# Dense item loads sent straight into xT, with the output bias moved into the layer-3 product and the bias set-up reworked to match

A Trainium2 kernel in raw Bass, reviewed for correctness before it was run.

## The reference

~~~python
import numpy as np
import jax
import jax.numpy as jnp
def _softmax(x, axis=-1):
    return jax.nn.softmax(x, axis=axis)
def _gelu(x):
    return jax.nn.gelu(x, approximate=True)
def _silu(x):
    return jax.nn.silu(x)
def _sigmoid(x):
    return jax.nn.sigmoid(x)
def _layernorm(x, axis=-1, eps=1e-05):
    m = jnp.mean(x, axis=axis, keepdims=True)
    v = jnp.var(x, axis=axis, keepdims=True)
    return (x - m) / jnp.sqrt(v + eps)
def _scatter_add(tgt, idx, src, axis=0):
    return tgt.at[idx].add(src)
def _segment_sum(src, seg, n):
    return jax.ops.segment_sum(src, seg, n)
kernel_name = 'mk_gnn_resnorm_d1_gnn_r64_60270e'
def setup_inputs(seed: int=0):
    np.random.seed(seed)
    _w = jnp.asarray
    def _rec_inputs():
        import jax
        import jax.numpy as jnp
        _gk = jax.random.key(seed)
        x = -0.000202 + 1 * jax.random.normal(jax.random.fold_in(_gk, 1), (50000, 128), jnp.float32)
        src = jax.random.randint(jax.random.fold_in(_gk, 2), (12500,), 0, 50000, jnp.int32)
        dst = jnp.minimum((50000 * jax.random.uniform(jax.random.fold_in(_gk, 3), (12500,)) ** 2.0).astype(jnp.int32), 49999)
        _o = jnp.argsort(dst, stable=True)
        src = src[_o]
        dst = dst[_o]
        edge_attr_128 = -5.16925e-05 + 1.00005 * jax.random.normal(jax.random.fold_in(_gk, 11), (12500, 128), jnp.float32)
        return (x, src, dst, edge_attr_128)
    x, src, dst, edge_attr_128 = _rec_inputs()
    def _L0_gnn_setup():
        import jax, jax.numpy as jnp
        import numpy as np
        N_NODES = 50000
        N_EDGES = 12500
        X_DIM = 128
        HID = 128
        IN_CH = X_DIM + HID
        OUT_CH = 128
        key = jax.random.key(seed)
        ks = jax.random.split(key, 10)
        x = jax.random.normal(ks[0], (N_NODES, X_DIM), dtype=jnp.float32)
        edge_index = jax.random.randint(ks[1], (2, N_EDGES), 0, N_NODES, dtype=jnp.int64)
        edge_attr = jax.random.normal(ks[2], (N_EDGES, HID), dtype=jnp.float32)
        def lin(k, fan_in, fan_out):
            k1, k2 = jax.random.split(k)
            bound = 1.0 / np.sqrt(fan_in)
            W = jax.random.uniform(k1, (fan_in, fan_out), minval=-bound, maxval=bound, dtype=jnp.float32)
            b = jax.random.uniform(k2, (fan_out,), minval=-bound, maxval=bound, dtype=jnp.float32)
            return (W, b)
        W0, b0 = lin(ks[3], IN_CH, HID)
        W2, b2 = lin(ks[4], HID, HID)
        W3, b3 = lin(ks[5], HID, OUT_CH)
        return {'x': x, 'edge_index': edge_index, 'edge_attr': edge_attr, 'W0': W0, 'b0': b0, 'W2': W2, 'b2': b2, 'W3': W3, 'b3': b3}
    _L0_gnn_all = _L0_gnn_setup()
    _L0_gnn_in = {k: v for k, v in _L0_gnn_all.items() if k in ('W0', 'b0', 'W2', 'b2', 'W3', 'b3')}
    del _L0_gnn_all
    return {'x': x, 'src': src, 'dst': dst, 'edge_attr_128': edge_attr_128, 'L0_gnn_W0': _L0_gnn_in['W0'], 'L0_gnn_b0': _L0_gnn_in['b0'], 'L0_gnn_W2': _L0_gnn_in['W2'], 'L0_gnn_b2': _L0_gnn_in['b2'], 'L0_gnn_W3': _L0_gnn_in['W3'], 'L0_gnn_b3': _L0_gnn_in['b3']}
def reference(x, src, dst, edge_attr_128, L0_gnn_W0, L0_gnn_b0, L0_gnn_W2, L0_gnn_b2, L0_gnn_W3, L0_gnn_b3):
    import jax
    import jax.numpy as jnp
    def _L0_gnn_ref(x, edge_index, edge_attr, W0, b0, W2, b2, W3, b3):
        import jax, jax.numpy as jnp
        import numpy as np
        N_NODES = 50000
        N_EDGES = 12500
        X_DIM = 128
        HID = 128
        IN_CH = X_DIM + HID
        OUT_CH = 128
        edge_sum = jax.ops.segment_sum(edge_attr, edge_index[0], num_segments=x.shape[0])
        inputs = jnp.concatenate([x, edge_sum], axis=1)
        h = jax.nn.elu(inputs @ W0 + b0)
        h = jax.nn.elu(h @ W2 + b2)
        out = h @ W3 + b3
        return out
    edge_index = jnp.stack([src, dst])
    x = _layernorm(x + _L0_gnn_ref(x, edge_index, edge_attr_128, L0_gnn_W0, L0_gnn_b0, L0_gnn_W2, L0_gnn_b2, L0_gnn_W3, L0_gnn_b3), axis=-1)
    return x
_drawn_inputs = setup_inputs
def setup_inputs(seed=0):
    import zlib
    import numpy as np
    out = dict(_drawn_inputs(seed))
    spreads = {}
    factors = {'L0_gnn_b0': 5.114}
    for name, (base, spread) in spreads.items():
        noise = np.random.default_rng([zlib.crc32(name.encode()), seed]).standard_normal(out[name].shape)
        drawn = base * np.exp(spread * noise) if base else spread * noise
        out[name] = jnp.asarray(drawn.astype(out[name].dtype))
    for name, factor in factors.items():
        out[name] = (out[name] * factor).astype(out[name].dtype)
    return out
~~~

## The kernel before

This version passed the check below.

Parts that the change does not touch are left out, as marked.

~~~python
from contextlib import ExitStack
import concourse.bass as bass
from concourse import mybir
ALU = mybir.AluOpType
ACT = mybir.ActivationFunctionType
AX_X = mybir.AxisListType.X
F32 = mybir.dt.float32
BF16 = mybir.dt.bfloat16
I32 = mybir.dt.int32
P = 128
J = 4
EPS = 1e-5
SKIP = 65536.0
ID_BITS = 14
KEY_MASK = 65535
SIGN = 31
TOP = 2 ** 30
PAD = 2.0 ** 127
def gnn_resnorm(nc, x, src, attr, W0, b0, W2, b2, W3, b3, x_items, key_rows, out):
    N, F = x.shape
    E = src.shape[0]
    SRC_ROWS = 125
    SRC_COLS = E // SRC_ROWS
    assert F == P and E == SRC_ROWS * SRC_COLS and SRC_COLS <= P
    assert N < KEY_MASK - 1024 and N < SKIP and E <= 2 ** ID_BITS and E < P * P
    EC = -(-E // P)
    ROWS = J * P
    ND = -(-N // ROWS)
    NE = -(-EC // J)
    LAST = ND + NE
    NI = LAST + 1
    SLOTS = 4
    SUM_SLOTS = 5
    AHEAD = 3
    LOG = 7
    def distances(k, low, high):
        return [1 << b for b in reversed(range(k)) if low <= b < high]
    first = sum(([("flip", k - 1, 0)] * (k > 1) + [("compare", k, d) for d in distances(k, 0, LOG)]
                 for k in range(1, LOG + 1)), [])
    GROUPS = [first[n:n + 7] for n in range(0, len(first), 7)]
    TURNED_FROM = len(GROUPS)
# ... lines 42 to 44 left out
    DONE = [1]
    for group in GROUPS:
        DONE.append(DONE[-1] + sum(2 if op[0] == "compare" else 1 for op in group))
    NET_AT = [1]
    for group in GROUPS:
        NET_AT.append((NET_AT[-1] + len(group)) % 2)
    SORT_AT = 1
    KEY_AT = SORT_AT + len(GROUPS)
    SUM_LEAD = 3
    SUMS = {ND - SUM_LEAD + g: g for g in range(NE)}
    END_AT = max(SUMS) + 2
    STEPS_END = NI + 5
    FUSED_FROM = 3
    assert KEY_AT + 2 < min(SUMS) and END_AT <= LAST
    with ExitStack() as ctx:
        def sb(name, shape, dt=F32):
            return ctx.enter_context(nc.sbuf_tensor(name, shape, dt))
        def psum(name):
            return ctx.enter_context(nc.psum_tensor(name, [P, J * P], F32))
        def sem(name):
            return ctx.enter_context(nc.semaphore(name))
        xT_ps = psum("xT_ps")
        l1_ps = psum("l1_ps")
        l2_ps = psum("l2_ps")
        z_ps = [psum(f"z_ps{k}") for k in range(2)]
        sum_ps = [psum(f"sum_ps{k}") for k in range(2)]
        turn_ps = psum("turn_ps")
        w0x = sb("w0x", [P, P])
        w0e = sb("w0e", [P, P])
        w2 = sb("w2", [P, P])
        w3 = sb("w3", [P, P])
        w3c = sb("w3c", [P, P])
        b_in = sb("b_in", [P, 3])
        w3_sum = sb("w3_sum", [P, 1])
        w3_mean = sb("w3_mean", [P, 1])
        minus_one = sb("minus_one", [P, 1])
        bias_x = sb("bias_x", [P, 1])
        bias1 = sb("bias1", [P, 1])
        neg_bias1 = sb("neg_bias1", [P, 1])
        bias2 = sb("bias2", [P, 1])
        neg_bias2 = sb("neg_bias2", [P, 1])
        bias_rest = sb("bias_rest", [P, 2])
        bias_low = sb("bias_low", [P, 2], BF16)
        bias_parts = sb("bias_parts", [P, 2, 3])
        bias_rows = sb("bias_rows", [P, 2, P], BF16)
        ones_row = sb("ones_row", [P, J * P], BF16)
        eps = sb("eps", [P, 1])
        diff_i = sb("diff_i", [P, P], I32)
        diff = sb("diff", [P, P])
        prow_i = sb("prow_i", [P, 1], I32)
        prow_f = sb("prow_f", [P, 1])
        ident = sb("ident", [P, P])
        center = sb("center", [P, P])
        zeros = sb("zeros", [P, P])
        next_row = sb("next_row", [P, P])
        first_row = sb("first_row", [P, P])
# ... lines 101 to 127 left out
        end_mask = sb("end_mask", [P, EC])
        keyB = sb("keyB", [P, SLOTS, ROWS])
        same = sb("same", [P, 2 * J, P])
        attr_edge = sb("attr_edge", [P, EC, P])
        x_edge = sb("x_edge", [P, EC, P])
        x_end = sb("x_end", [P, P])
        sumT = sb("sumT", [P, SUM_SLOTS, ROWS])
        end_parts = sb("end_parts", [P, EC, 2])
        tails = sb("tails", [P, EC])
        lastT = sb("lastT", [P, EC])
        last_sum = sb("last_sum", [P, P])
        end_sumT = sb("end_sumT", [P, EC])
        x_sb = sb("x_sb", [P, SLOTS, J * P])
        xT = sb("xT", [P, SLOTS, J * P])
        e1 = sb("e1", [P, 2, J * P])
        e2 = sb("e2", [P, 2, J * P])
        h1 = sb("h1", [P, 2, J * P])
        h2 = sb("h2", [P, 2, J * P])
        sq = sb("sq", [P, J, P])
        ssq = sb("ssq", [P, 2, J])
        seed = sb("seed", [P, 2, J])
        newton = sb("newton", [P, 2, J])
        rstd = sb("rstd", [P, 2, J])
        o_sb = sb("o_sb", [P, SLOTS, J * P])
        weights_loaded = sem("weights_loaded")
        src_loaded = sem("src_loaded")
        consts_made = sem("consts_made")
        dve_chain = sem("dve_chain")
        setup_mm = sem("setup_mm")
        b3_ready = sem("b3_ready")
        biases_ready = sem("biases_ready")
        net_done = sem("net_done")
# ... lines 160 to 179 left out
        x_end_loaded = sem("x_end_loaded")
        xT_ps_ready = sem("xT_ps_ready")
        xT_ready = sem("xT_ready")
        l1_ready = sem("l1_ready")
        exp1_ready = sem("exp1_ready")
# ... lines 185 to 189 left out
        h2_ready = sem("h2_ready")
        z_ready = sem("z_ready")
        ssq_ready = sem("ssq_ready")
        log_ready = sem("log_ready")
# ... lines 194 to 199 left out
        x_got = [sem(f"x_got{k}") for k in range(SLOTS)]
        x_loaded = [sem(f"x_loaded{k}") for k in range(SLOTS)]
        stored = [sem(f"stored{k}") for k in range(SLOTS)]
        scattered = [sem(f"scattered{k}") for k in range(SLOTS)]
        DENSE_ON = [len(range(k, ND, SLOTS)) for k in range(SLOTS)]
        def at_least(eng, semaphore, value):
            if value > 0:
                eng.wait_ge(semaphore, value)
        def group_cols(g):
            return min(J, EC - J * g)
        def got(g):
            return 16 * sum(group_cols(k) for k in range(g % SLOTS, g + 1, SLOTS))
        def is_dense(c):
            return c < ND
        def item_in(c):
            return 0 <= c < NI
        def blocks(c):
            return J if is_dense(c) else 1 if c == LAST else group_cols(c - ND)
        def scatters(c):
            return 16 * sum(blocks(k) for k in range(ND, c + 1) if k % SLOTS == c % SLOTS)
        def rows(c):
            return EC if c == LAST else P
        def cols(c):
            return blocks(c) * rows(c)
        def fused(s, layer):
            if s < KEY_AT:
                return FUSED_FROM <= s
            return layer == 2 and s % 2 == 0 and is_dense(s - 2)
        def run(parts, beside):
            beside = list(beside)
            for part in parts:
                part()
                if beside:
                    beside.pop(0)()
            for part in beside:
                part()
        block = ctx.enter_context(nc.Block())
        @block.sync
        def _(sp):
            sp.dma_start(src_i[0:SRC_ROWS, :], src.rearrange("(p c) -> p c", p=SRC_ROWS)).then_inc(src_loaded, 16)
            sp.dma_start(w3[:], W3[:, :]).then_inc(weights_loaded, 16)
            sp.dma_start(w0x[:], W0[0:P, :]).then_inc(weights_loaded, 16)
            sp.dma_start(w2[:], W2[:, :]).then_inc(weights_loaded, 16)
            for k, b in enumerate((b0, b2, b3)):
                sp.dma_start(b_in[:, k:k + 1], b.rearrange("(p a) -> p a", a=1)).then_inc(weights_loaded, 16)
            sp.dma_start(w0e[:], W0[P:2 * P, :]).then_inc(weights_loaded, 16)
            def rows_of(ap, c):
                first = N - ROWS if c == ND - 1 else c * ROWS
                return ap[first:first + ROWS, :].rearrange("(p j) f -> p (j f)", p=P)
            def load(c):
                if not is_dense(c):
                    return
                k = c % SLOTS
                at_least(sp, xT_ready, c - SLOTS + 1)
                sp.dma_start(x_sb[:, k, :], x_items[c * P:(c + 1) * P, :]).then_inc(x_loaded[k], 16)
            def store(c):
                sp.wait_ge(o_ready, c + 1)
                if c == ND - 1:
                    sp.wait_ge(stored[(c - 1) % SLOTS], 16 * DENSE_ON[(c - 1) % SLOTS])
                sp.dma_start(rows_of(out, c), o_sb[:, c % SLOTS, :]).then_inc(stored[c % SLOTS], 16)
            def load_keys(g):
                k = g % SLOTS
                size = P * group_cols(g)
                at_least(sp, same_ready, J * (g - SLOTS + 1))
                sp.dma_start(keyB[:, k, 0:size],
                             key_rows[g * ROWS:g * ROWS + size].rearrange("(a e) -> a e", a=1).to_broadcast([P, size]))\
                    .then_inc(keyB_loaded[k], 16)
            for c in range(AHEAD):
                load(c)
            for c in range(STEPS_END):
                load(c + AHEAD)
                if 0 <= c - 4 < ND:
                    store(c - 4)
                if c == KEY_AT + 1:
                    sp.wait_ge(keyA_ready, 1)
                    sp.dma_start(key_rows.rearrange("(c e) -> c e", e=P), keyA[0:EC, :]).then_inc(keys_stored, 16)
                if c == KEY_AT + 3:
                    sp.wait_ge(keys_stored, 16)
                    for g in range(SLOTS):
                        load_keys(g)
                if c in SUMS and SUMS[c] + SLOTS < NE:
                    load_keys(SUMS[c] + SLOTS)
            for k in range(SLOTS):
                sp.wait_ge(stored[k], 16 * DENSE_ON[k])
        @block.gpsimd
        def _(pool):
# ... lines 286 to 290 left out
            def pace(half):
                first = KEY_AT - 1
                pool.wait_ge(o_ready, first + half * (ND - 6 - first) // (2 * NE))
            def gather(g):
                k = g % SLOTS
# ... lines 296 to 310 left out
            def scatter_out(c):
                k = c % SLOTS
                pool.wait_ge(o_ready, c + 1)
                if c == LAST:
                    nc.gpsimd.indirect_dma_start(
                        out=out[:, :], out_offset=bass.IndirectOffsetOnAxis(ap=end_i[0:EC, 1:2], axis=0),
                        in_=o_sb[0:EC, k, 0:P], in_offset=None, bounds_check=N - 1, oob_is_err=False,
                    ).then_inc(scattered[k], 16)
                    return
                for j in range(blocks(c)):
                    col = J * (c - ND) + j
                    nc.gpsimd.indirect_dma_start(
                        out=out[:, :], out_offset=bass.IndirectOffsetOnAxis(ap=target_i[:, col:col + 1], axis=0),
                        in_=o_sb[:, k, j * P:(j + 1) * P], in_offset=None, bounds_check=N - 1, oob_is_err=False,
                    ).then_inc(scattered[k], 16)
            pool.wait_ge(edge_ready, 1)
# ... lines 327 to 335 left out
            for k in range(SLOTS):
                pool.wait_ge(stored[k], 16 * DENSE_ON[k])
            for c in range(ND, NI):
                scatter_out(c)
            for c in range(NI - SLOTS, NI):
                pool.wait_ge(scattered[c % SLOTS], scatters(c))
        @block.tensor
        def _(pe):
            T = nc.tensor
            def small_products():
                pe.wait_ge(weights_loaded, 16 * 7)
                pe.wait_ge(b3_ready, 1)
                T.matmul(l1_ps[:, 0:1], w2[:], minus_one[:], start=True, stop=True)
                T.matmul(l2_ps[:, 0:1], center[:], b_in[:, 2:3], start=True, stop=False)
                T.matmul(l2_ps[:, 0:1], w3c[:], minus_one[:], start=False, stop=True).then_inc(setup_mm, 1)
                pe.wait_ge(b3_ready, 2)
                T.matmul(z_ps[0][:, 0:1], w0x[:], bias_x[:], start=True, stop=True).then_inc(setup_mm, 1)
            def turn_biases():
                pe.wait_ge(biases_ready, 2)
                for k in range(2):
                    mm = T.transpose(sum_ps[k][0:3, 0:P], bias_parts[:, k, :], ident[:])
                mm.then_inc(setup_mm, 1)
            def turn_net(n):
                pe.wait_ge(net_done, DONE[TURNED_FROM + n])
                T.transpose(turn_ps[:, (n % 2) * P:(n % 2 + 1) * P], net[:, NET_AT[TURNED_FROM + n], :], ident[:])\
                    .then_inc(net_turned, 1)
            def row_keys():
                pe.wait_ge(keyA_ready, 2)
                T.matmul(turn_ps[:, 3 * P:3 * P + 1], next_row[:], end_next[:], start=True, stop=True).then_inc(key_mm, 1)
                pe.wait_ge(key_ready, 1)
                T.matmul(sum_ps[0][:, 0:EC], first_row[:], key[:], start=True, stop=True)
                T.matmul(sum_ps[1][:, 0:EC], last_row[:], key[:], start=True, stop=True).then_inc(key_mm, 1)
            def turn_target():
                pe.wait_ge(target_known, 1)
                T.transpose(turn_ps[:, 2 * P:3 * P], target[:], ident[:]).then_inc(target_turned, 1)
            def sums(g):
                def one(j):
                    def do():
                        c = J * g + j
                        if j == 0:
                            pe.wait_ge(attr_got[g % SLOTS], got(g))
                            at_least(pe, sum_ready, g - 1)
                        pe.wait_ge(same_ready, c + 1)
                        T.matmul(sum_ps[g % 2][:, j * P:(j + 1) * P], attr_edge[:, c, :], same[:, c % (2 * J), :],
                                 start=True, stop=True).then_inc(same_free, 1)
                    return do
                if g == 0:
                    pe.wait_ge(ends_ready, 1)
                return [one(j) for j in range(group_cols(g))]
            def end_sums():
                pe.wait_ge(last_ready, 1)
                T.transpose(turn_ps[0:EC, 0:P], lastT[:], ident[:]).then_inc(last_turned, 1)
                pe.wait_ge(last_sum_ready, 1)
                T.matmul(turn_ps[:, P:P + EC], last_sum[0:EC, :], end_mask[0:EC, :], start=True, stop=True)\
                    .then_inc(end_sum_mm, 1)
            def add_bias(ps, k, n, done):
                T.matmul(ps, bias_rows[0:3, k, :], ones_row[0:3, 0:n], start=False, stop=True).then_inc(done, 1)
            def layer1(s, c):
                n = cols(c)
                pe.wait_ge(xT_ready, c + 1)
                at_least(pe, h1_ready, c)
                ps = l1_ps[:, 0:n]
                alone = is_dense(c) and not fused(s, 1)
                mm = T.matmul(ps, w0x[:], xT[:, c % SLOTS, 0:n], start=True, stop=alone)
                if alone:
                    mm.then_inc(l1_ready, 1)
                elif is_dense(c):
                    add_bias(ps, 0, n, l1_ready)
                elif c == LAST:
                    pe.wait_ge(end_sum_ready, 1)
                    T.matmul(ps, w0e[:], end_sumT[:, :], start=False, stop=True).then_inc(l1_ready, 1)
                else:
                    g = c - ND
                    pe.wait_ge(sum_ready, g + 1)
                    T.matmul(ps, w0e[:], sumT[:, g % SUM_SLOTS, 0:n], start=False, stop=True).then_inc(l1_ready, 1)
            def turn(c):
                q = rows(c)
                if c == LAST:
                    pe.wait_ge(x_end_loaded, 16)
                else:
                    pe.wait_ge(x_got[(c - ND) % SLOTS], got(c - ND))
                at_least(pe, xT_ready, c)
                for j in range(blocks(c)):
                    rows_in = x_end[0:q, :] if c == LAST else x_edge[:, J * (c - ND) + j, :]
                    mm = T.transpose(xT_ps[:, j * q:(j + 1) * q], rows_in, ident[0:q, 0:q])
                mm.then_inc(xT_ps_ready, 1)
            def layer2(s, c):
                n = cols(c)
                pe.wait_ge(h1_ready, c + 1)
                at_least(pe, h2_ready, c)
                mm = T.matmul(l2_ps[:, 0:n], w2[:], h1[:, c % 2, 0:n], start=True, stop=not fused(s, 2))
                if fused(s, 2):
                    add_bias(l2_ps[:, 0:n], 1, n, l2_ready)
                else:
                    mm.then_inc(l2_ready, 1)
            def layer3(c):
                q = rows(c)
                pe.wait_ge(h2_ready, c + 1)
                at_least(pe, o_ready, c - 1)
                for j in range(blocks(c)):
                    z = z_ps[c % 2][0:q, j * P:(j + 1) * P]
                    T.matmul(z, xT[:, c % SLOTS, j * q:(j + 1) * q], center[:], start=True, stop=False)
                    mm = T.matmul(z, h2[:, c % 2, j * q:(j + 1) * q], w3c[:], start=False, stop=True)
                mm.then_inc(z_ready, 1)
            small_products()
            for c in range(STEPS_END):
                if c == FUSED_FROM:
                    pe.wait_ge(biases_ready, 3)
                if c == END_AT:
                    end_sums()
                parts = []
                if item_in(c - 1):
                    parts.append(lambda: layer1(c, c - 1))
                if item_in(c) and not is_dense(c):
                    parts.append(lambda: turn(c))
                if item_in(c - 2):
                    parts.append(lambda: layer2(c, c - 2))
                if item_in(c - 3):
                    parts.append(lambda: layer3(c - 3))
                beside = []
                if c == 1:
                    beside = [turn_biases]
                elif SORT_AT + TURNED_FROM <= c <= KEY_AT:
                    beside = [lambda: None, lambda: turn_net(c - SORT_AT - TURNED_FROM)]
                elif c == KEY_AT + 1:
                    beside = [lambda: None, row_keys]
                elif c == KEY_AT + 2:
                    beside = [lambda: None, turn_target]
                elif c in SUMS:
                    beside = sums(SUMS[c])
                run(parts, beside)
        @block.scalar
        def _(act):
            A = nc.scalar
            def copy_sums(g):
                n = P * group_cols(g)
                act.wait_ge(same_free, J * g + group_cols(g))
                at_least(act, l1_ready, ND + g - SUM_SLOTS + 1 if g >= SUM_SLOTS else 0)
                at_least(act, parts_ready, g - SUM_SLOTS + 1)
                A.copy(sumT[:, g % SUM_SLOTS, 0:n], sum_ps[g % 2][:, 0:n]).then_inc(sum_ready, 1)
            def turned(c):
                n = cols(c)
                if is_dense(c):
                    act.wait_ge(x_loaded[c % SLOTS], 16 * (c // SLOTS + 1))
                    turned_x = x_sb[:, c % SLOTS, :]
                else:
                    act.wait_ge(xT_ps_ready, c - ND + 1)
                    turned_x = xT_ps[:, 0:n]
                at_least(act, z_ready, c - SLOTS + 1)
                A.activation(xT[:, c % SLOTS, 0:n], turned_x, ACT.Identity, bias=bias_x[:, 0:1]).then_inc(xT_ready, 1)
            def exp(c, ps, ready, bias, e, free, done):
                n = cols(c)
                act.wait_ge(ready, c + 1)
                at_least(act, free, c - 1)
                A.activation(e[:, c % 2, 0:n], ps[:, 0:n], ACT.Exp, bias=bias[:, 0:1]).then_inc(done, 1)
            def squares(c):
                q = rows(c)
                b = blocks(c)
                act.wait_ge(z_ready, c + 1)
                at_least(act, rstd_ready, c - 1)
                at_least(act, ssq_ready, c)
                for j in range(b):
                    t = A.activation(sq[0:q, j, :], z_ps[c % 2][0:q, j * P:(j + 1) * P], ACT.Square,
                                     scale=float(P) ** -0.5, accum_out=ssq[0:q, c % 2, j:j + 1])
                t.then_inc(ssq_ready, 1)
                act.wait_ge(ssq_ready, c + 1)
                A.activation(seed[0:q, c % 2, 0:b], ssq[0:q, c % 2, 0:b], ACT.Ln, bias=eps[0:q, 0:1]).then_inc(log_ready, 1)
                act.wait_ge(log_ready, c + 1)
                A.activation(seed[0:q, c % 2, 0:b], seed[0:q, c % 2, 0:b], ACT.Exp, scale=-0.5).then_inc(seed_ready, 1)
            A.preload_act_table_set("natural_log_exp_and_others")
            act.wait_ge(biases_ready, 1)
            for c in range(STEPS_END):
                parts = []
                if item_in(c - 1):
                    parts.append(lambda: exp(c - 1, l1_ps, l1_ready, minus_one if fused(c, 1) and is_dense(c - 1) else bias1, e1,
                                             h1_ready, exp1_ready))
                if item_in(c):
                    parts.append(lambda: turned(c))
                if item_in(c - 2):
                    parts.append(lambda: exp(c - 2, l2_ps, l2_ready, minus_one if fused(c, 2) else bias2, e2,
                                             h2_ready, exp2_ready))
                if item_in(c - 3):
                    parts.append(lambda: squares(c - 3))
                run(parts, [])
                if c in SUMS:
                    copy_sums(SUMS[c])
        @block.vector
        def _(dve):
            chain = [0]
            def link(ins):
                chain[0] += 1
                ins.then_inc(dve_chain, 1)
                dve.wait_ge(dve_chain, chain[0])
            V = nc.vector
            def constants():
                V.memset(zeros[:], 0.0)
                V.memset(minus_one[:], -1.0)
                V.memset(eps[:], EPS)
                V.memset(ones_row[:], 1.0)
                V.memset(net[:, 0, :], PAD)
                V.memset(dup[:], 0.0)
                dve.wait_ge(consts_made, 2)
                V.tensor_copy(prow_f[:], prow_i[:])
                link(V.tensor_copy(diff[:], diff_i[:]))
                V.tensor_scalar(ident[:], diff[:], 0.0, None, ALU.is_equal)
                link(V.tensor_scalar(center[:], diff[:], 0.0, -1.0 / P, ALU.is_equal, ALU.add))
            def row_constants():
                V.tensor_scalar(next_row[:], diff[:], 1.0, None, ALU.is_equal)
                V.tensor_scalar(first_row[:], zeros[:], prow_f[:, 0:1], 0.0, ALU.add, ALU.is_equal)
                V.tensor_scalar(last_row[:], zeros[:], prow_f[:, 0:1], float(P - 1), ALU.add, ALU.is_equal)
            def biases():
                dve.wait_ge(weights_loaded, 16 * 7)
                link(V.reduce_sum(w3_sum[:], w3[:], AX_X))
                link(V.tensor_scalar(w3_mean[:], w3_sum[:], 1.0 / P, None, ALU.mult))
                V.tensor_scalar(w3c[:], w3[:], w3_mean[:, 0:1], None, ALU.subtract).then_inc(b3_ready, 1)
                dve.wait_ge(setup_mm, 1)
                V.tensor_copy(bias_x[:], l2_ps[:, 0:1]).then_inc(b3_ready, 1)
                link(V.tensor_scalar(bias2[:], l1_ps[:, 0:1], b_in[:, 1:2], None, ALU.add))
                V.tensor_scalar(neg_bias2[:], bias2[:], -1.0, None, ALU.mult)
                dve.wait_ge(setup_mm, 2)
                link(V.tensor_tensor(bias1[:], b_in[:, 0:1], z_ps[0][:, 0:1], ALU.subtract))
                V.tensor_scalar(neg_bias1[:], bias1[:], -1.0, None, ALU.mult).then_inc(biases_ready, 1)
            def split_biases():
                V.tensor_scalar(bias_rest[:, 0:1], bias1[:], 1.0, None, ALU.add)
                link(V.tensor_scalar(bias_rest[:, 1:2], bias2[:], 1.0, None, ALU.add))
                for part in range(3):
                    link(V.tensor_copy(bias_low[:], bias_rest[:]))
                    if part < 2:
                        link(V.tensor_copy(bias_parts[:, :, part], bias_low[:]))
                        link(V.tensor_tensor(bias_rest[:], bias_rest[:], bias_parts[:, :, part], ALU.subtract))
                    else:
                        V.tensor_copy(bias_parts[:, :, part], bias_low[:]).then_inc(biases_ready, 1)
            def keep_biases():
                dve.wait_ge(setup_mm, 3)
                V.tensor_copy(bias_rows[0:3, 0, :], sum_ps[0][0:3, 0:P])
                V.tensor_copy(bias_rows[0:3, 1, :], sum_ps[1][0:3, 0:P]).then_inc(biases_ready, 1)
            def pack():
                dve.wait_ge(consts_made, 4)
                V.tensor_scalar(word_half[:], word_i[:], 1, None, ALU.logical_shift_right)
                V.tensor_scalar(flips[:, LOG, :], word_i[:], LOG - 1, SIGN, ALU.logical_shift_right, ALU.logical_shift_left)
                V.tensor_scalar(flips[:, LOG + 1, :], word_i[:], 1, SIGN, ALU.logical_shift_right, ALU.logical_shift_left)
                V.tensor_scalar(edge_id[0:SRC_ROWS, :], edge_id[0:SRC_ROWS, :], TOP, None, ALU.bitwise_or)
                dve.wait_ge(src_loaded, 16)
                link(V.tensor_scalar(src_high[0:SRC_ROWS, :], src_i[0:SRC_ROWS, :], ID_BITS, None, ALU.logical_shift_left))
                V.tensor_tensor(word_gray[:], word_i[:], word_half[:], ALU.bitwise_xor)
                link(V.tensor_tensor(net[0:SRC_ROWS, 0, 0:SRC_COLS].bitcast(I32), src_high[0:SRC_ROWS, :], edge_id[0:SRC_ROWS, :],
                                     ALU.bitwise_or))
                V.tensor_tensor(net[:, 1, :].bitcast(I32), net[:, 0, :].bitcast(I32), flips[:, LOG + 1, :], ALU.bitwise_xor)\
                    .then_inc(net_done, 1)
                for k in range(LOG):
                    last = V.tensor_scalar(flips[:, k, :], word_gray[:], k, SIGN, ALU.logical_shift_right, ALU.logical_shift_left)
                link(last)
            def sort_group(n):
                half = [NET_AT[n]]
                done = [DONE[n]]
                def one(m):
                    op, k, d = GROUPS[n][m]
                    to = net[:, 1 - half[0], :]
                    if m == 0 and n >= TURNED_FROM:
                        t = n - TURNED_FROM
                        dve.wait_ge(net_turned, t + 1)
                        words = turn_ps[:, (t % 2) * P:(t % 2 + 1) * P]
                    else:
                        dve.wait_ge(net_done, done[0])
                        words = net[:, half[0], :]
# ... lines 601 to 606 left out
                    elif op == "flip":
                        mask = flips[:, k if k < LOG else LOG if k == 2 * LOG - 1 else k - LOG, :]
                        V.tensor_tensor(to.bitcast(I32), words.bitcast(I32), mask, ALU.bitwise_xor).then_inc(net_done, 1)
                        done[0] += 1
                    else:
                        V.tensor_copy(to, words).then_inc(net_done, 1)
                        done[0] += 1
                    half[0] = 1 - half[0]
                def some(first, last):
                    def do():
                        for m in range(first, min(last, len(GROUPS[n]))):
                            one(m)
                    return do
                return [some(0, 2), some(2, 4), some(4, 6), some(6, 8)]
            def sorted_keys():
                dve.wait_ge(net_done, DONE[-1])
# ... lines 623 to 625 left out
                t = len(GROUPS) - TURNED_FROM
                words = turn_ps[:, (t % 2) * P:(t % 2) * P + EC].bitcast(I32)
                V.tensor_scalar(edge_i[:], words, 2 ** ID_BITS - 1, None, ALU.bitwise_and).then_inc(edge_ready, 1)
                link(V.tensor_scalar(key_i[:], words, ID_BITS, KEY_MASK, ALU.logical_shift_right, ALU.bitwise_and))
                V.tensor_scalar(x_i[:], key_i[:], N - 1, None, ALU.min).then_inc(x_i_ready, 1)
                V.tensor_copy(key[:], key_i[:]).then_inc(key_ready, 1)
# ... lines 632 to 635 left out
            def targets():
                dve.wait_ge(key_mm, 1)
                link(V.tensor_scalar(end_before[:], turn_ps[:, 3 * P:3 * P + 1], -1.0, None, ALU.add))
                link(V.scalar_tensor_tensor(out=dup[:, 1, :], in0=keyA[:], scalar=keyA[:, P - 1:P], in1=dup[:, 0, :],
                                            op0=ALU.is_equal, op1=ALU.max))
                V.tensor_tensor(end_dup[:], end_before[:], keyA[:, P - 1:P], ALU.is_equal)
                link(V.scalar_tensor_tensor(out=dup[:, 2, :], in0=keyA[:], scalar=end_before[:, 0:1], in1=dup[:, 1, :],
                                            op0=ALU.is_equal, op1=ALU.max))
                V.scalar_tensor_tensor(out=target[:], in0=dup[:, 2, :], scalar=SKIP, in1=keyA[:],
                                       op0=ALU.mult, op1=ALU.add).then_inc(target_known, 1)
                dve.wait_ge(key_mm, 2)
                V.tensor_copy(firsts[:], sum_ps[0][:, 0:EC])
                link(V.tensor_copy(ends[:], sum_ps[1][:, 0:EC]))
                V.scalar_tensor_tensor(out=end_target[:], in0=end_dup[:], scalar=SKIP, in1=keyA[:, P - 1:P],
                                       op0=ALU.mult, op1=ALU.add)
                V.tensor_tensor(goes_on[:, 1:EC], firsts[:, 1:EC], ends[:, 0:EC - 1], ALU.is_equal)
                V.tensor_tensor(stops[:, 1:EC], ends[:, 1:EC], ends[:, 0:EC - 1], ALU.not_equal)
                link(V.tensor_scalar(end_mask[:], ends[:], keyA[:, P - 1:P], None, ALU.is_equal))
                V.tensor_scalar(end_i[:, 0:1], keyA[:, P - 1:P], float(N - 1), None, ALU.min)
                V.tensor_tensor(goes_on[:, 1:EC], goes_on[:, 1:EC], stops[:, 1:EC], ALU.mult)
                V.tensor_copy(end_i[:, 1:2], end_target[:]).then_inc(ends_ready, 1)
            def keep_target():
                dve.wait_ge(target_turned, 1)
                V.tensor_copy(target_i[:], turn_ps[:, 2 * P:2 * P + EC]).then_inc(target_ready, 1)
            def masks(g):
                def one(j):
                    def do():
                        c = J * g + j
                        if j == 0:
                            dve.wait_ge(keyB_loaded[g % SLOTS], 16 * (g // SLOTS + 1))
                        at_least(dve, same_free, c + 1 - 2 * J)
                        V.tensor_scalar(same[:, c % (2 * J), :], keyB[:, g % SLOTS, P * j:P * j + P],
                                        key[:, c:c + 1], None, ALU.is_equal).then_inc(same_ready, 1)
                    return do
                return [one(j) for j in range(group_cols(g))]
            def keep_parts(g):
                b = group_cols(g)
# ... lines 673 to 675 left out
            def end_sums():
                dve.wait_ge(parts_ready, NE)
                V.tensor_copy(lastT[:, EC - 1:EC], end_parts[:, EC - 1:EC, 1])
                link(V.tensor_tensor(tails[:, 1:EC], end_parts[:, 1:EC, 0], goes_on[:, 1:EC], ALU.mult))
                V.tensor_tensor(lastT[:, 0:EC - 1], end_parts[:, 0:EC - 1, 1], tails[:, 1:EC], ALU.add).then_inc(last_ready, 1)
                dve.wait_ge(last_turned, 1)
                V.tensor_copy(last_sum[0:EC, :], turn_ps[0:EC, 0:P]).then_inc(last_sum_ready, 1)
                dve.wait_ge(end_sum_mm, 1)
                V.tensor_copy(end_sumT[:], turn_ps[:, P:P + EC]).then_inc(end_sum_ready, 1)
            def elu(add_first, c, ps, bias, neg_bias, e, exp_ready, min_ready, h, used, done):
                n = cols(c)
                dve.wait_ge(exp_ready, c + 1)
# ... lines 688 to 692 left out
                mins[min_ready] = mins.get(min_ready, 0) + 1
                V.tensor_scalar(e[:, c % 2, 0:n], e[:, c % 2, 0:n], 1.0, bias[:, 0:1], ALU.min, ALU.add).then_inc(min_ready, 1)
                dve.wait_ge(min_ready, mins[min_ready])
                at_least(dve, used, c - 1)
# ... lines 697 to 762 left out
_INS = ['x', 'src', 'edge_attr_128', 'L0_gnn_W0', 'L0_gnn_b0', 'L0_gnn_W2', 'L0_gnn_b2', 'L0_gnn_W3', 'L0_gnn_b3']
def kernel(**inputs):
# ... lines 765 to 770 left out
    for name in _INS:
        a = _np.ascontiguousarray(inputs[name])
        arrays[f"in_{name}_dram"] = a
        args.append(nc.dram_tensor(f"in_{name}_dram", a.shape, _mybir.dt.from_np(a.dtype), kind="ExternalInput").ap())
# ... lines 775 to 778 left out
    x_items = nc.dram_tensor("x_items_dram", turned.shape, _mybir.dt.from_np(turned.dtype), kind="ExternalInput").ap()
    columns = -(-inputs['src'].shape[0] // P)
    key_rows = nc.dram_tensor("key_rows_dram", (columns * P,), _mybir.dt.float32, kind="Internal").ap()
    out = nc.dram_tensor("out_0_dram", inputs['x'].shape, _mybir.dt.float32, kind="ExternalOutput").ap()
# ... lines 783 to 786 left out
~~~

## The change

The change removes the ScalarE pass that added `bias_x` to every dense item. The DMA now loads `x_items` directly into `xT`, and layer 1 uses the plain `b0`. The output bias is split into three bf16 parts, turned into rows, and added to `z_ps` by one short matmul that opens each layer-3 bank. ScalarE then copies only the gathered edge items, and layer 2 stops using the fused bias after the sort.

~~~diff
--- before.py
+++ after.py
@@ -82,11 +82,12 @@
         bias1 = sb("bias1", [P, 1])
         neg_bias1 = sb("neg_bias1", [P, 1])
         bias2 = sb("bias2", [P, 1])
         neg_bias2 = sb("neg_bias2", [P, 1])
-        bias_rest = sb("bias_rest", [P, 2])
-        bias_low = sb("bias_low", [P, 2], BF16)
-        bias_parts = sb("bias_parts", [P, 2, 3])
+        bias_rest = sb("bias_rest", [P, 3])
+        bias_low = sb("bias_low", [P, 3], BF16)
+        bias_parts = sb("bias_parts", [P, 3, 3])
+        z_rows = sb("z_rows", [P, J * P], BF16)
         bias_rows = sb("bias_rows", [P, 2, P], BF16)
         ones_row = sb("ones_row", [P, J * P], BF16)
         eps = sb("eps", [P, 1])
         diff_i = sb("diff_i", [P, P], I32)
@@ -136,9 +137,8 @@
         tails = sb("tails", [P, EC])
         lastT = sb("lastT", [P, EC])
         last_sum = sb("last_sum", [P, P])
         end_sumT = sb("end_sumT", [P, EC])
-        x_sb = sb("x_sb", [P, SLOTS, J * P])
         xT = sb("xT", [P, SLOTS, J * P])
         e1 = sb("e1", [P, 2, J * P])
         e2 = sb("e2", [P, 2, J * P])
         h1 = sb("h1", [P, 2, J * P])
@@ -221,11 +221,9 @@
             return EC if c == LAST else P
         def cols(c):
             return blocks(c) * rows(c)
         def fused(s, layer):
-            if s < KEY_AT:
-                return FUSED_FROM <= s
-            return layer == 2 and s % 2 == 0 and is_dense(s - 2)
+            return FUSED_FROM <= s < KEY_AT
         def run(parts, beside):
             beside = list(beside)
             for part in parts:
                 part()
@@ -249,10 +247,10 @@
             def load(c):
                 if not is_dense(c):
                     return
                 k = c % SLOTS
-                at_least(sp, xT_ready, c - SLOTS + 1)
-                sp.dma_start(x_sb[:, k, :], x_items[c * P:(c + 1) * P, :]).then_inc(x_loaded[k], 16)
+                at_least(sp, z_ready, c - SLOTS + 1)
+                sp.dma_start(xT[:, k, :], x_items[c * P:(c + 1) * P, :]).then_inc(x_loaded[k], 16)
             def store(c):
                 sp.wait_ge(o_ready, c + 1)
                 if c == ND - 1:
                     sp.wait_ge(stored[(c - 1) % SLOTS], 16 * DENSE_ON[(c - 1) % SLOTS])
@@ -347,15 +345,13 @@
                 pe.wait_ge(b3_ready, 1)
                 T.matmul(l1_ps[:, 0:1], w2[:], minus_one[:], start=True, stop=True)
                 T.matmul(l2_ps[:, 0:1], center[:], b_in[:, 2:3], start=True, stop=False)
                 T.matmul(l2_ps[:, 0:1], w3c[:], minus_one[:], start=False, stop=True).then_inc(setup_mm, 1)
-                pe.wait_ge(b3_ready, 2)
-                T.matmul(z_ps[0][:, 0:1], w0x[:], bias_x[:], start=True, stop=True).then_inc(setup_mm, 1)
             def turn_biases():
                 pe.wait_ge(biases_ready, 2)
                 for k in range(2):
-                    mm = T.transpose(sum_ps[k][0:3, 0:P], bias_parts[:, k, :], ident[:])
-                mm.then_inc(setup_mm, 1)
+                    T.transpose(sum_ps[k][0:3, 0:P], bias_parts[:, k, :], ident[:])
+                T.transpose(turn_ps[0:3, 0:P], bias_parts[:, 2, :], ident[:]).then_inc(setup_mm, 1)
             def turn_net(n):
                 pe.wait_ge(net_done, DONE[TURNED_FROM + n])
                 T.transpose(turn_ps[:, (n % 2) * P:(n % 2 + 1) * P], net[:, NET_AT[TURNED_FROM + n], :], ident[:])\
                     .then_inc(net_turned, 1)
@@ -391,9 +387,12 @@
             def add_bias(ps, k, n, done):
                 T.matmul(ps, bias_rows[0:3, k, :], ones_row[0:3, 0:n], start=False, stop=True).then_inc(done, 1)
             def layer1(s, c):
                 n = cols(c)
-                pe.wait_ge(xT_ready, c + 1)
+                if is_dense(c):
+                    pe.wait_ge(x_loaded[c % SLOTS], 16 * (c // SLOTS + 1))
+                else:
+                    pe.wait_ge(xT_ready, c - ND + 1)
                 at_least(pe, h1_ready, c)
                 ps = l1_ps[:, 0:n]
                 alone = is_dense(c) and not fused(s, 1)
                 mm = T.matmul(ps, w0x[:], xT[:, c % SLOTS, 0:n], start=True, stop=alone)
@@ -413,9 +412,9 @@
                 if c == LAST:
                     pe.wait_ge(x_end_loaded, 16)
                 else:
                     pe.wait_ge(x_got[(c - ND) % SLOTS], got(c - ND))
-                at_least(pe, xT_ready, c)
+                at_least(pe, xT_ready, c - ND)
                 for j in range(blocks(c)):
                     rows_in = x_end[0:q, :] if c == LAST else x_edge[:, J * (c - ND) + j, :]
                     mm = T.transpose(xT_ps[:, j * q:(j + 1) * q], rows_in, ident[0:q, 0:q])
                 mm.then_inc(xT_ps_ready, 1)
@@ -431,12 +430,14 @@
             def layer3(c):
                 q = rows(c)
                 pe.wait_ge(h2_ready, c + 1)
                 at_least(pe, o_ready, c - 1)
+                T.matmul(z_ps[c % 2][0:q, 0:blocks(c) * P], ones_row[0:3, 0:q], z_rows[0:3, 0:blocks(c) * P],
+                         start=True, stop=False, skip_group_check=True)
                 for j in range(blocks(c)):
                     z = z_ps[c % 2][0:q, j * P:(j + 1) * P]
-                    T.matmul(z, xT[:, c % SLOTS, j * q:(j + 1) * q], center[:], start=True, stop=False)
-                    mm = T.matmul(z, h2[:, c % 2, j * q:(j + 1) * q], w3c[:], start=False, stop=True)
+                    T.matmul(z, xT[:, c % SLOTS, j * q:(j + 1) * q], center[:], start=False, stop=False, skip_group_check=True)
+                    mm = T.matmul(z, h2[:, c % 2, j * q:(j + 1) * q], w3c[:], start=False, stop=True, skip_group_check=True)
                 mm.then_inc(z_ready, 1)
             small_products()
             for c in range(STEPS_END):
                 if c == FUSED_FROM:
@@ -474,16 +475,11 @@
                 at_least(act, parts_ready, g - SUM_SLOTS + 1)
                 A.copy(sumT[:, g % SUM_SLOTS, 0:n], sum_ps[g % 2][:, 0:n]).then_inc(sum_ready, 1)
             def turned(c):
                 n = cols(c)
-                if is_dense(c):
-                    act.wait_ge(x_loaded[c % SLOTS], 16 * (c // SLOTS + 1))
-                    turned_x = x_sb[:, c % SLOTS, :]
-                else:
-                    act.wait_ge(xT_ps_ready, c - ND + 1)
-                    turned_x = xT_ps[:, 0:n]
+                act.wait_ge(xT_ps_ready, c - ND + 1)
                 at_least(act, z_ready, c - SLOTS + 1)
-                A.activation(xT[:, c % SLOTS, 0:n], turned_x, ACT.Identity, bias=bias_x[:, 0:1]).then_inc(xT_ready, 1)
+                A.copy(xT[:, c % SLOTS, 0:n], xT_ps[:, 0:n]).then_inc(xT_ready, 1)
             def exp(c, ps, ready, bias, e, free, done):
                 n = cols(c)
                 act.wait_ge(ready, c + 1)
                 at_least(act, free, c - 1)
@@ -508,9 +504,9 @@
                 parts = []
                 if item_in(c - 1):
                     parts.append(lambda: exp(c - 1, l1_ps, l1_ready, minus_one if fused(c, 1) and is_dense(c - 1) else bias1, e1,
                                              h1_ready, exp1_ready))
-                if item_in(c):
+                if item_in(c) and not is_dense(c):
                     parts.append(lambda: turned(c))
                 if item_in(c - 2):
                     parts.append(lambda: exp(c - 2, l2_ps, l2_ready, minus_one if fused(c, 2) else bias2, e2,
                                              h2_ready, exp2_ready))
@@ -548,15 +544,15 @@
                 link(V.reduce_sum(w3_sum[:], w3[:], AX_X))
                 link(V.tensor_scalar(w3_mean[:], w3_sum[:], 1.0 / P, None, ALU.mult))
                 V.tensor_scalar(w3c[:], w3[:], w3_mean[:, 0:1], None, ALU.subtract).then_inc(b3_ready, 1)
                 dve.wait_ge(setup_mm, 1)
-                V.tensor_copy(bias_x[:], l2_ps[:, 0:1]).then_inc(b3_ready, 1)
+                V.tensor_copy(bias_x[:], l2_ps[:, 0:1])
                 link(V.tensor_scalar(bias2[:], l1_ps[:, 0:1], b_in[:, 1:2], None, ALU.add))
                 V.tensor_scalar(neg_bias2[:], bias2[:], -1.0, None, ALU.mult)
-                dve.wait_ge(setup_mm, 2)
-                link(V.tensor_tensor(bias1[:], b_in[:, 0:1], z_ps[0][:, 0:1], ALU.subtract))
+                link(V.tensor_copy(bias1[:], b_in[:, 0:1]))
                 V.tensor_scalar(neg_bias1[:], bias1[:], -1.0, None, ALU.mult).then_inc(biases_ready, 1)
             def split_biases():
+                V.tensor_copy(bias_rest[:, 2:3], bias_x[:])
                 V.tensor_scalar(bias_rest[:, 0:1], bias1[:], 1.0, None, ALU.add)
                 link(V.tensor_scalar(bias_rest[:, 1:2], bias2[:], 1.0, None, ALU.add))
                 for part in range(3):
                     link(V.tensor_copy(bias_low[:], bias_rest[:]))
@@ -565,9 +561,11 @@
                         link(V.tensor_tensor(bias_rest[:], bias_rest[:], bias_parts[:, :, part], ALU.subtract))
                     else:
                         V.tensor_copy(bias_parts[:, :, part], bias_low[:]).then_inc(biases_ready, 1)
             def keep_biases():
-                dve.wait_ge(setup_mm, 3)
+                dve.wait_ge(setup_mm, 2)
+                for j in range(J):
+                    V.tensor_copy(z_rows[0:3, j * P:(j + 1) * P], turn_ps[0:3, 0:P])
                 V.tensor_copy(bias_rows[0:3, 0, :], sum_ps[0][0:3, 0:P])
                 V.tensor_copy(bias_rows[0:3, 1, :], sum_ps[1][0:3, 0:P]).then_inc(biases_ready, 1)
             def pack():
                 dve.wait_ge(consts_made, 4)
~~~

## The check

The check is the build for the chip, then a run in the instruction-level simulator with its race detector on. The run must end, and the outputs must be finite and agree with the reference within bounds. The ways it can end:

A. it passes
B. a data race: two accesses to the same memory (SBUF, PSUM or DRAM) that nothing orders, a PSUM bank conflict among them
C. a semaphore race: a wait that different increments can meet, or an increment or clear that is not ordered with a wait and can change what the wait sees
D. deadlock or hang: instructions wait on each other for ever, whether the build finds the cycle, the simulator stops, or the run times out
E. NaN or inf turns up in an output or on the way
F. wrong values: finite, but they differ from the reference by more than the check allows
G. a read of memory that was never written or still holds another tile's data, or an access out of bounds
H. the build refuses the kernel: no space, an operand or instruction that the hardware rules do not allow, or a check of the builder such as low-precision accumulation
I. the chip stops the program with an error

## The review, before the run

Sizes: ND = 98, EC = 98, NE = 25, LAST = 123, SLOTS = 4. `KEY_AT` is well below 95.

**xT slots.** SP writes slot c % 4 after `at_least(sp, z_ready, c - SLOTS + 1)`, so layer 3 of item c-4 has finished. Layer 1 of that item came earlier on the same engine. PE then waits for `x_loaded[c % SLOTS]` at `16 * (c // SLOTS + 1)`. Two loads never share a semaphore in flight, because the earlier one was consumed before `z_ready` rose. Edge items still wait for `z_ready` in `turned`. Safe.

**xT_ready recount.** Only items from ND on increment it. `layer1` waits for c-ND+1 and `turn` for c-ND, which agree with one increment per edge item.

**Deadlock.** At step c SP waits for layer 3 of item c-1, which PE issues at step c+2. That step needs layer 1 of item c+1, whose load left SP at step c-2. It also needs `o_ready` of item c-3. The key store on SP moves later, but the DVE masks that use its keys start at step 94. No cycle found.

**Set-up counts.** `setup_mm` now reaches 2, with waits at 1 and 2. `b3_ready` reaches 1, with one wait at 1. `biases_ready` still reaches 3.

**z accumulation.** The opening matmul has start=True over all `blocks(c) * P` columns, at most 512 fp32, which is one bank. It sets the written-bits for every column, so the later start=False products add. This follows the Trainium skill's PSUM page, which has only the first matmul of a bank clear the bits. For LAST, q = 98 and one block, and the shapes agree. `z_rows` is ready in time: layer 3 of item 0 is in step 3, after `pe.wait_ge(biases_ready, 3)`.

**turn_ps.** `turn_biases` uses columns 0:P. DVE reads them before `biases_ready` reaches 3, and `turn_net` starts at step 6. Safe.

**Numerics.** Three bf16 parts recover about 24 bits of `bias_x`. It is already centred, so adding it after `center` is equivalent. `bias1 = b0` is right for unshifted x. `bias_x` and `bias_rest` are covered by the following `link`.

**l1_ps and l2_ps at start-up: the least trusted place.** `small_products` writes `l1_ps[:, 0:1]` and signals `setup_mm` = 1. DVE then copies `l2_ps` to `bias_x`. Next it reads `l1_ps[:, 0:1]` in `link(V.tensor_scalar(bias2[:], l1_ps[:, 0:1], b_in[:, 1:2], None, ALU.add))`. The next PE writer of that bank is layer 1 of item 0, at step 1.

Before the change, that matmul waited for `xT_ready` >= 1. ScalarE gave this only after `act.wait_ge(biases_ready, 1)`, which DVE raises after reading `l1_ps`. That chain ordered the reuse.

Now layer 1 of item 0 waits only for `x_loaded[0]` >= 16. Load 0 on SP has no wait, since `z_ready` >= -3 is dropped by `at_least`. `at_least(pe, h1_ready, 0)` is dropped too. The removed `pe.wait_ge(b3_ready, 2)` no longer delays PE either.

Step 0 issues nothing on PE. In step 1, `run` calls `layer1` before `turn_biases`, so the `biases_ready` >= 2 wait comes too late.

So the 512-column PE write to `l1_ps` and DVE's read of its column 0 are unordered. They touch the same bytes and the same bank and quadrants. If the write lands first, `bias2` takes a product of x, and every later row is wrong. A race detector that follows ordering should report it whatever the timing.

`l2_ps` is safe: layer 2 of item 0 waits for `h1_ready` >= 1, which DVE raises after `biases`.

Chances: A 7%, B 84%, C 1%, D 1%, E 1%, F 3%, G 1%, H 2%, I 0%.

Forecast: B

## The result

The version failed with a data race.

~~~text
PsumBankConflict: PSUM bank conflict (core 0): DVE READ(l1_ps) and the earlier PE WRITE(l1_ps) both use PSUM bank 1, partitions 0-31, and nothing orders them: the earlier instruction is PE instruction #4 and engine DVE is only synchronized with PE instructions through #3. Two engines may not access one 2048-byte PSUM bank within the same 32-partition quadrant at the same time, reads included and whether or not their bytes overlap (here partitions 0-127 on PE and 0-127 on DVE): the bank is one single-ported RAM per partition and the hardware does not arbitrate. On trn2 the NEFF runs to completion and NRT reports TRAINIUM_NC_ERROR_TYPE_PSUM_COLLISION (NRT_EXEC_COMPLETED_WITH_ERR, code 1004), a colliding read can return corrupted data and a colliding Activation or DVE write is mostly dropped; measured for every pairing of a PE write, an Activation read or write and a DVE read or write in one block, clean across quadrants and across banks. Order the two with a semaphore wait, or put them on different banks. (neuron-cc's scheduler fences such pairs, in a pass concourse does not run; Tile serializes the accesses to each PSUM bank.)
Prior Instruction I-1534 :  PE Matmult wait:S[x_loaded0]>=16 out=[dt.float32@l1_ps_set:[[512, 128], [1, 512]]] in=[dt.float32@xT_set:[[2048, 128], [1, 512]], dt.float32@w0x_set:[[128, 128], [1, 128]]] start_tensor_calc=True stop_tensor_calc=True tile_size=(128, 128) tile_position=(0, 0)  update:S[l1_ready]++1
Current Instruction I-6445 : DVE TensorScalarPtr out=[dt.float32@bias2_set:[[1, 128], [1, 1]]] in=[dt.float32@l1_ps_set:[[512, 128], [1, 1]], dt.float32@b_in_set+1:[[3, 128], [1, 1]]] op0=AluOpType.add reverse0=False op1=AluOpType.bypass reverse1=False apply_transpose=False is_tensor_scalar_addr=False is_scalar_tensor_tensor=False is_tensor_tensor_scan=False negate_second_output=False  update:S[dve_chain]++1
~~~

## The repair

A later version passed the same check. Against the failing version:

~~~diff
--- before.py
+++ after.py
@@ -433,18 +433,19 @@
                 at_least(pe, o_ready, c - 1)
                 T.matmul(z_ps[c % 2][0:q, 0:blocks(c) * P], ones_row[0:3, 0:q], z_rows[0:3, 0:blocks(c) * P],
                          start=True, stop=False, skip_group_check=True)
                 for j in range(blocks(c)):
                     z = z_ps[c % 2][0:q, j * P:(j + 1) * P]
                     T.matmul(z, xT[:, c % SLOTS, j * q:(j + 1) * q], center[:], start=False, stop=False, skip_group_check=True)
                     mm = T.matmul(z, h2[:, c % 2, j * q:(j + 1) * q], w3c[:], start=False, stop=True, skip_group_check=True)
                 mm.then_inc(z_ready, 1)
             small_products()
+            pe.wait_ge(biases_ready, 1)
             for c in range(STEPS_END):
                 if c == FUSED_FROM:
                     pe.wait_ge(biases_ready, 3)
                 if c == END_AT:
                     end_sums()
                 parts = []
                 if item_in(c - 1):
                     parts.append(lambda: layer1(c, c - 1))
                 if item_in(c) and not is_dense(c):
~~~

## Why

The fault is an ordering that the change removed without replacing it. It concerns the reuse of PSUM tensor `l1_ps` at start-up.

**Two users of one bank.** `small_products` writes `l1_ps[:, 0:1]` with `T.matmul(l1_ps[:, 0:1], w2[:], minus_one[:], start=True, stop=True)`. DVE reads that column in `biases`, with `link(V.tensor_scalar(bias2[:], l1_ps[:, 0:1], b_in[:, 1:2], None, ALU.add))`. The next PE writer of the bank is layer 1 of item 0, which writes all 512 columns.

**What ordered them before.** Layer 1 waited with `pe.wait_ge(xT_ready, c + 1)`. For item 0 that count came from ScalarE's `turned`, and ScalarE passed `act.wait_ge(biases_ready, 1)` first. DVE raises `biases_ready` on `neg_bias1`, after a `link` has waited for the `bias2` instruction. So the wait for data in `xT` also carried "DVE has read `l1_ps`".

The deleted `pe.wait_ge(b3_ready, 2)` was not that order. Its second increment sat on the `bias_x` copy, which comes before the `bias2` read.

**What the change leaves.** For dense items `xT` is now filled by DMA, and layer 1 waits with `pe.wait_ge(x_loaded[c % SLOTS], 16 * (c // SLOTS + 1))`. For item 0 this is `x_loaded[0]` >= 16. The load has no wait of its own, since `at_least(sp, z_ready, c - SLOTS + 1)` has the value -3 and is dropped. `at_least(pe, h1_ready, c)` has 0 and is dropped too. The first wait on `biases_ready` by PE is in `turn_biases`, which `run` calls after `layer1` in step 1.

**The message.** `small_products` issues three matmuls, and the third carries `.then_inc(setup_mm, 1)`. DVE's `dve.wait_ge(setup_mm, 1)` therefore covers PE through #3, the figure the tool prints. Step 0 issues nothing on PE, so #4 is layer 1 of item 0. The printed instruction agrees: `wait:S[x_loaded0]>=16`, 512 columns into `l1_ps`, start and stop both True. The other party is the DVE instruction that writes `bias2`. The tool calls the PE write the earlier one, so the overwrite came before the read in the simulated order.

**The repair.** Its only added line is `pe.wait_ge(biases_ready, 1)` after `small_products()`. When `biases_ready` is 1, `bias2` has completed, because its `link` waits on `dve_chain` before `neg_bias1` is issued. No later PE matmul can then reach `l1_ps` before that read. This is a real order between the two accesses, so it cures the fault.

It adds no cycle. `biases_ready` = 1 needs `b3_ready` and `setup_mm` = 1. The waits shown on DVE before it raises the first are on loads, constants and its own `dve_chain`, not on PE, and PE has issued the instruction for the second before the new wait.

The other lines in the repair's diff are unchanged context. The direct loads into `xT`, the bias row that opens each `z_ps` bank and the new semaphore counts all stayed, and the repaired version passed. They were not the fault.

**Not settled.** The run stopped at the conflict, so it does not show what wrong outputs would have followed. Moving the set-up product to a bank that PE does not reuse so early would be another way to separate the two (not run).

## On a chip

Yes, it could do harm: the Trainium skill's page on PSUM says the hardware does not arbitrate a TensorE write against a VectorE access in one bank and quadrant, that it reports error 1004, and that a colliding read can return wrong data. If the write finishes first instead, the code shows `bias2` taking a product of `x`, so layer 2 would be wrong for all rows (not run). How the two would be timed on a chip is not shown.

## The review in hindsight

The review named the right letter, bank and pair of instructions. The step that decided it was asking what the old wait had carried besides its data: "ScalarE gave this only after `act.wait_ge(biases_ready, 1)`, which DVE raises after reading `l1_ps`."

It then put item 0 into every remaining wait and found that two of them vanish: "`at_least(pe, h1_ready, 0)` is dropped too." It also checked the order inside step 1, where `run` calls `layer1` before `turn_biases`. Without that, the wait for `biases_ready` >= 2 could have been taken for cover.

It treated `l2_ps` separately and closed it with `h1_ready`. The passing repair does not test that step, since its wait also orders the reuse of `l2_ps`. No real flaw shows in the argument.

## What to carry to other kernels

When a stage between two engines is removed, list everything its semaphore implied, not only the data it announced. Here `xT_ready` also meant that the set-up had finished reading a PSUM bank. Work out the waits of the first trip with real numbers, because guards such as `at_least` drop values of zero and below, and a scratch use of a bank during set-up may then have nothing ordering its reuse. Check PSUM by bank and quadrant: a one-column read conflicts with another engine's unordered write to that bank in the same quadrant, whichever columns the write names.
